# A change to a kernel

A Trainium2 kernel in Tile for eight cores. Each change is traced through the code before it is run; then its result is given, and at the end why.

## The inputs

From the reference program:

~~~python
kernel_name = 'mk_audio_tower_d1_tok_audfeat2048_r4_40c506'
~~~

The reference program's inputs, by name, type and shape, before any split over the cores:

~~~text
x: bfloat16 [64, 4096, 1]
L0_tok_W: bfloat16 [512, 128]
L0_tok_b: bfloat16 [512]
L0_attn_Wq: bfloat16 [3, 512, 512]
L0_attn_Wk: bfloat16 [3, 512, 512]
L0_attn_Wv: bfloat16 [3, 512, 512]
L0_attn_fc_w: bfloat16 [512, 512]
L0_attn_fc_b: bfloat16 [512]
L0_ffn_gate_w: bfloat16 [512, 8]
L0_ffn_w1: bfloat16 [8, 512, 448]
L0_ffn_w2: bfloat16 [8, 448, 512]
L0_ffn_w3: bfloat16 [8, 512, 448]
L0_ffn_sw1: bfloat16 [512, 448]
L0_ffn_sw2: bfloat16 [448, 512]
L0_ffn_sw3: bfloat16 [512, 448]
L0_ffn_expert_bias: bfloat16 [8]
~~~

## The kernel

This version passes the check below.

~~~python
from contextlib import ExitStack
import ml_dtypes
import numpy as np
from concourse import bass, mybir
from concourse.dve_ops import TENSOR_MUL_SAT
from concourse.libnrt import get_dma_mask_from_physical
from concourse.libnrt import ArmIdentity
F32 = mybir.dt.float32
BF = mybir.dt.bfloat16
F16 = mybir.dt.float16
AF = mybir.ActivationFunctionType
ALU = mybir.AluOpType
AX = mybir.AxisListType
I32 = mybir.dt.int32
D = 512
NB = 8
NT = 63
T = NB * NT
TP = 2 * NT
NJ = T // TP
H = 3
E = 8
HID = 448
EPS = 1e-5
RA = 32
NBUF = (5, 4)
NCH = [min(4, -(-(2 * 504 // (p + 1) - RA) // 128)) for p in range(8)]
def input_shard_spec():
    return {"x": (("core_a", "core_b", "hbm"), None, None)}
def _consts():
    n = 128
    ident = np.eye(n)
    tri = np.triu(np.ones((n, n)), 1)
    ones = np.ones((n, n))
    ca = np.concatenate([ident, tri, ones], axis=1).astype(np.float16)
    iota = np.broadcast_to(np.arange(T)[None, :], (n, T)).astype(np.float16)
    rowsel = np.zeros((E, E, n), np.float16)
    for e in range(E):
        rowsel[e, e, :] = 1
    blk = np.arange(TP) // NT
    m = np.zeros((2, TP + T))
    m[0, :TP] = blk == 0
    m[1, :TP] = blk == 1
    m[0, TP:] = np.tile(np.where(blk == 1, -1e30, 0.0), NJ)
    m[1, TP:] = np.tile(np.where(blk == 0, -1e30, 0.0), NJ)
    pidx = np.arange(n)[:, None] + n * np.arange(4)[None, :]
    desc = np.broadcast_to(np.arange(E, 0, -1)[None, :], (n, E))
    thr = np.broadcast_to(RA + n * np.arange(4)[None, :], (n, 4))
    cap = np.broadcast_to(TP * np.array([4, 3, 2, 1])[None, :] - RA, (n, 4))
    eidx = np.broadcast_to(np.arange(E)[None, :], (n, E))
    rmod = np.arange(n)[:, None] % RA
    f32 = np.concatenate([pidx, desc, thr, cap, eidx, rmod], axis=1).astype(np.float32)
    sela = np.zeros((E, 2, 4, RA), np.float16)
    for e in range(E):
        sela[e, e // 4, e % 4, :] = 1
    rowsel = np.concatenate([rowsel.reshape(E, -1), sela.reshape(E, -1)], axis=1)
    return ca, iota, rowsel, m.astype(ml_dtypes.bfloat16), f32
def _ranks():
    by_rank = {}
    for k in range(512):
        a = ArmIdentity(k, n=512)
        by_rank[a.node_id_4, a.logical] = a.pa
    return by_rank
def kernel(tc, ins, outs):
    nc = tc.nc
    v = nc.vector
    x = ins["x"]
    out = outs[0]
    names = ("ca", "iota", "rowsel", "mask", "cf")
    cnp = dict(zip(names, _consts()))
    cdr = {k: nc.inline_tensor(a, name=k + "_d") for k, a in cnp.items()}
    groups = [list(range(8))]
    by_rank = _ranks()
    outf = out[:, :, :].rearrange("(r a) n f -> r (a n) f", r=8)
    with (
        tc.sbuf_pool(name="const", bufs=1) as cp,
        tc.sbuf_pool(name="wts", bufs=NBUF[0]) as wp,
        tc.sbuf_pool(name="act", bufs=1) as ap_,
        tc.sbuf_pool(name="sm", bufs=4) as sm,
        tc.psum_pool(name="acc", bufs=1) as pacc,
        tc.psum_pool(name="pw", bufs=4) as pw,
        ExitStack() as es,
    ):
        def psum(shape, dt=F32):
            return pw.tile(shape, dt, name="pw", tag="w")
        dts = {"ca": F16, "iota": F16, "rowsel": F16, "mask": BF, "cf": F32}
        cs = {k: cp.tile(list(a.shape), dts[k], name=k) for k, a in cnp.items()}
        ident = cs["ca"][:, 0:128]
        tri = cs["ca"][:, 128:256]
        ones = cs["ca"][:, 256:384]
        iota = cs["iota"]
        rowsel = cs["rowsel"][:, 0 : E * 128].rearrange("p (e n) -> p e n", e=E)
        sela = cs["rowsel"][:, E * 128 :].rearrange("p (g n) -> p g n", g=2)
        cbf = cs["mask"]
        c32 = cs["cf"]
        identb = cp.tile([128, 128], BF, name="identb")
        onesb = cp.tile([1, 128], BF, name="onesb")
        mhalf = cp.tile([128, 1], F32, name="mhalf")
        v.memset(mhalf[:], -0.5)
        bias = cp.tile([1, 2, D], BF, name="bias")
        gw = cp.tile([128, 4, E], BF, name="gw")
        ebias = cp.tile([128, E], BF, name="ebias")
        acc = [pacc.tile([128, D], F32, name=f"acc{j}") for j in range(NJ)]
        x2 = ap_.tile([128, NJ, D], F16, name="x2")
        nc.gpsimd.memset(x2[96:128], 0)
        hs = [ap_.tile([128, 4, 512], BF, name=f"h{i}") for i in range(3)]
        Ps = [ap_.tile([128, NJ, T], BF, name=f"P{i}") for i in range(2)]
        PTs = [ap_.tile([128, 4, T + 2], BF, name=f"PT{i}") for i in range(2)]
        PTa = [ap_.tile([128, T + 2], BF, name=f"PTa{i}") for i in range(2)]
        hA = ap_.tile([128, E, 4, RA], BF, name="hA")
        nc.gpsimd.memset(hA[64:128, :, 3, :], 0)
        for t in PTa:
            nc.gpsimd.memset(t[:, T:], 0)
        for t in hs:
            nc.gpsimd.memset(t[:], 0)
        for t in Ps:
            nc.gpsimd.memset(t[96:128], 0)
        for t in PTs:
            nc.gpsimd.memset(t[:, :, T:], 0)
        x2T = ap_.tile([128, 4, T], F16, name="x2T")
        def acc_add(j, lhsT, rhs):
            nc.tensor.matmul(acc[j][0 : lhsT.shape[-1], :], lhsT, rhs, start=False, stop=True, skip_group_check=True)
        def layernorm(dst, j):
            st = sm.tile([TP, 6], F32, name="bst", tag="bst")
            mv = sm.tile([TP, 2], F32, name="bmv", tag="bmv")
            rs = sm.tile([TP, 1], F32, name="brs", tag="brs")
            nm = sm.tile([TP, 1], F32, name="bnm", tag="bnm")
            v.bn_stats(st[:], acc[j][0:TP, :])
            v.bn_aggr(mv[:], st[:])
            nc.gpsimd.tensor_scalar(rs[:], mv[:, 1:2], EPS, None, op0=ALU.add)
            nc.gpsimd.tensor_tensor(rs[:], rs[:], mhalf[0:TP, :], op=ALU.pow)
            v.scalar_tensor_tensor(nm[:], mv[:, 0:1], -1.0, rs[:], op0=ALU.mult, op1=ALU.mult)
            nc.scalar.activation(
                dst[0:TP, j, :], acc[j][0:TP, :], AF.Identity, bias=nm[:], scale=rs[:]
            )
        wpools = [wp]
        nw = [0]
        def wbuf(shape, tag):
            return wpools[nw[0] % sum(NBUF) >= NBUF[0]].tile(shape, BF, name=tag, tag=tag)
        def load_expert(eng, w1, w3, w2):
            gu = wbuf([128, 4, 2 * HID], "gu")
            eng.dma_start(out=gu[:, :, 0:HID], in_=w1)
            eng.dma_start(out=gu[:, :, HID:512], in_=w3[:, :, 384:448])
            eng.dma_start(out=gu[:, :, 512:896], in_=w3[:, :, 0:384])
            dn = wbuf([128, 4, D], "dn")
            nw[0] += 1
            v.memset(dn[64:128, 3, :], 0)
            eng.dma_start(out=dn[:, 0:3, :], in_=w2[0])
            eng.dma_start(out=dn[0:64, 3, :], in_=w2[1])
            return gu, dn
        def expert_src(e):
            if isinstance(e, int) and e < 0:
                w1, w3, w2 = (ins[f"L0_ffn_sw{k}"][:, :].unsqueeze(0) for k in (1, 3, 2))
            else:
                w1, w3, w2 = (ins[f"L0_ffn_w{k}"][bass.ds(e, 1)] for k in (1, 3, 2))
            up = [w.rearrange("o (p c) n -> p (o c) n", c=4) for w in (w1, w3)]
            return (
                *up,
                (
                    w2[:, 0:384, :].rearrange("o (c p) n -> p (o c) n", p=128),
                    w2[:, 384:448, :].rearrange("o p n -> p (o n)"),
                ),
            )
        with tc.sbuf_pool(name="att", bufs=2, side="right") as at:
            early = ExitStack()
            ea = early.enter_context(tc.sbuf_pool(name="early", bufs=1))
            gm = at.tile([128, 8, 2, 2, 128], F16, name="gm", bufs=1)
            gg = at.tile([128, 8, 3, 2, 128], F16, name="gg", bufs=1)
            gmsend = ea.tile([128, 2, 2, 128], F16, name="gmsend", bufs=1)
            ggsend = ea.tile([128, 3, 2, 128], F16, name="ggsend", bufs=1)
            wq = ea.tile([128, 4, D], BF, name="wq", bufs=1)
            wk = ea.tile([128, 4, D], BF, name="wk", bufs=1)
            patchT = ea.tile([128, T + 2], BF, name="patchT", bufs=1)
            tokwT = ea.tile([128, D], BF, name="tokwT", bufs=1)
            xn = ea.tile([TP, NJ, D], F16, name="xn", bufs=1)
            xnT = at.tile([128, 4, T], F16, name="xnT", bufs=1)
            rr = "(p c) e -> p c e"
            with tc.collective(replica_groups=groups, shared_outs=[gm[:], gg[:]], sems=2) as cc:
                xseg = ea.tile([128, NJ, 128], BF, name="xseg", bufs=1)
                tokw = ea.tile([128, 4, 128], BF, name="tokw", bufs=1)
                xa = x[:, :, :]
                v.memset(xseg[96:128, NJ - 1, :], 0)
                nc.sync.dma_start(
                    out=xseg[:, 0:3, :],
                    in_=bass.AP(xa.tensor, 0, [[64, 128], [64 * 128, 3], [1, 128]]),
                )
                nc.scalar.dma_start(
                    out=xseg[0:127, 3, :],
                    in_=bass.AP(xa.tensor, 3 * 64 * 128, [[64, 127], [1, 128]]),
                )
                nc.sync.dma_start(
                    out=tokw[:], in_=ins["L0_tok_W"][:, :].rearrange("(c p) k -> p c k", p=128)
                )
                nc.scalar.dma_start(out=cs["ca"][:], in_=cdr["ca"][:, :])
                nc.scalar.dma_start(out=bias[:, 0, :], in_=ins["L0_tok_b"][:].unsqueeze(0))
                pid = nc.sync.partition_id()
                pa = nc.sync.snap((pid // 4) * 256)
                pb = nc.sync.snap((pid % 4) * 128)
                wqs = [ea.tile([128, 4, 256], BF, name=f"wqs{h}", bufs=1) for h in (1, 2)]
                wvs = [ea.tile([128, 4, 256], BF, name=f"wvs{h}", bufs=1) for h in range(3)]
                wks = [ea.tile([128, 4, 128], BF, name=f"wks{h}", bufs=1) for h in (1, 2)]
                fcs = ea.tile([128, D], BF, name="fcs", bufs=1)
                for h in (1, 2):
                    nc.sync.dma_start(
                        out=wqs[h - 1][:],
                        in_=ins["L0_attn_Wq"][h].rearrange(rr, c=4)[:, :, bass.ds(pa, 256)],
                    )
                    nc.sync.dma_start(
                        out=wks[h - 1][:],
                        in_=ins["L0_attn_Wk"][h].rearrange(rr, c=4)[:, :, bass.ds(pb, 128)],
                    )
                nc.scalar.dma_start(out=wq[:], in_=ins["L0_attn_Wq"][0].rearrange(rr, c=4))
                nc.scalar.dma_start(out=wk[:], in_=ins["L0_attn_Wk"][0].rearrange(rr, c=4))
                nc.sync.dma_start(out=fcs[:], in_=ins["L0_attn_fc_w"][bass.ds(pb, 128), :])
                for h in range(3):
                    nc.sync.dma_start(
                        out=wvs[h][:],
                        in_=ins["L0_attn_Wv"][h].rearrange(rr, c=4)[:, :, bass.ds(pa, 256)],
                    )
                nc.sync.dma_start(out=cbf[:], in_=cdr["mask"][:, :])
                nc.sync.dma_start(out=bias[:, 1, :], in_=ins["L0_attn_fc_b"][:].unsqueeze(0))
                v.memset(patchT[:, T:], 0)
                v.tensor_copy(identb[:], ident)
                v.tensor_copy(onesb[:], ones[0:1, :])
                pt = psum([128, NJ, 128], BF)
                for j in range(NJ):
                    nc.tensor.transpose(pt[:, j, :], xseg[:, j, :], identb[:])
                v.tensor_copy(
                    patchT[:, 0:T].rearrange("p (b n) -> p b n", n=NT),
                    pt[:].rearrange("p j (b n) -> p (j b) n", n=64)[:, :, 0:NT],
                )
                pt2 = psum([128, 4, 128], BF)
                for c in range(4):
                    nc.tensor.transpose(pt2[:, c, :], tokw[:, c, :], identb[:])
                nc.scalar.copy(tokwT[:], pt2[:].rearrange("p c f -> p (c f)"))
                for j in range(NJ):
                    nc.tensor.matmul(
                        acc[j][:], patchT[:, j * TP : j * TP + 128], tokwT[:], start=True, stop=False
                    )
                    nc.tensor.matmul(acc[j][:], onesb[:], bias[:, 0, :], start=False, stop=True)
                    layernorm(xn, j)
                def part(dst, lw, rw, scale):
                    p = psum([128, 2, 128])
                    for i in range(2):
                        for dc in range(4):
                            nc.tensor.matmul(
                                p[:, i, :], lw[:, dc, i * 128 : (i + 1) * 128], rw[:, dc, :],
                                start=dc == 0, stop=dc == 3,
                            )
                    v.tensor_scalar(dst, p[:], scale, None, op0=ALU.mult)
                def gather(k, dst, src):
                    inc = cc.remote_dma_broadcast_einops(
                        dst[:].rearrange("p r a b c -> p r (a b c)"),
                        src[:].rearrange("p a b c -> p (a b c)"),
                        remote_sem=cc.sems[k], repeat="R p f -> S p R f",
                    )
                    return inc
                for m in range(2):
                    part(gmsend[:, m], wqs[m], wks[m], 1.0)
                inc0 = gather(0, gm, gmsend)
                for j in range(NJ):
                    p = psum([128, 4, TP], F16)
                    for c in range(4):
                        nc.tensor.transpose(
                            p[:, c, :], xn[:, j, c * 128 : (c + 1) * 128], ident[0:TP, 0:TP]
                        )
                    v.tensor_copy(xnT[:, :, j * TP : (j + 1) * TP], p[:])
                fcT = ea.tile([128, 4, 128], BF, name="fcT", bufs=1)
                p = psum([128, 4, 128], BF)
                for dc in range(4):
                    nc.tensor.transpose(p[:, dc, :], fcs[:, dc::4], identb[:])
                v.tensor_copy(fcT[:], p[:])
                for h in range(3):
                    part(ggsend[:, h], wvs[h], fcT, 1.0 / H)
                inc1 = gather(1, gg, ggsend)
                M0 = at.tile([128, 4, D], F16, name="M0", bufs=1)
                for c in range(4):
                    p = psum([128, D])
                    for dc in range(4):
                        nc.tensor.matmul(
                            p[:], wq[:, dc, c * 128 : (c + 1) * 128], wk[:, dc, :],
                            start=dc == 0, stop=dc == 3,
                        )
                    nc.scalar.copy(M0[:, c, :], p[:])
                scale = 1.0 / float(np.sqrt(np.float32(D)))
                def Mw(h, ec, c):
                    if h == 0:
                        return M0[:, ec, c * 128 : (c + 1) * 128]
                    return gm[:, (ec // 2) * 4 + c, h - 1, ec % 2, :]
                def Gw(h, ec):
                    a = (ec // 2) * 4
                    return gg[:, a : a + 4, h, ec % 2, :]
                def scores(h):
                    QT = at.tile([128, 4, T], F16, name="QT")
                    for c in range(4):
                        p = psum([128, T])
                        for ec in range(4):
                            nc.tensor.matmul(
                                p[:], Mw(h, ec, c), xnT[:, ec, :], start=ec == 0, stop=ec == 3
                            )
                        v.tensor_scalar(QT[:, c, :], p[:], scale, None, op0=ALU.mult)
                    s = psum([TP, NJ, TP])
                    nc.tensor.matmul(
                        s[:].rearrange("p j n -> p (j n)"), cbf[0:2, 0:TP], cbf[0:2, TP:],
                        start=True, stop=False,
                    )
                    for j in range(NJ):
                        js = slice(j * TP, (j + 1) * TP)
                        for ec in range(4):
                            nc.tensor.matmul(
                                s[:, j, :], xnT[:, ec, js], QT[:, ec, js],
                                start=False, stop=(ec == 3 and j == NJ - 1),
                            )
                    nmx = sm.tile([TP, NJ], F32, name="nmx", tag="nmx")
                    den = sm.tile([TP, NJ], F32, name="den", tag="den")
                    v.tensor_reduce(nmx[:], s[:], axis=AX.X, op=ALU.max, negate=True)
                    w = at.tile([TP, NJ, TP], F16, name="w")
                    for j in range(NJ):
                        nc.scalar.activation(
                            w[:, j, :], s[:, j, :], AF.Exp, bias=nmx[:, j : j + 1],
                            accum_out=den[:, j : j + 1],
                        )
                    rec = sm.tile([TP, NJ], F32, name="rec", tag="rec")
                    v.reciprocal(rec[:], den[:])
                    return w, rec
                def values(h, wr, then=None):
                    w, rec = wr
                    V = at.tile([TP, NJ, D], F16, name="V")
                    for j in range(NJ + 1):
                        if j < NJ:
                            p = psum([TP, D])
                            for ec in range(4):
                                nc.tensor.matmul(
                                    p[:].rearrange("p (a b) -> p a b", a=4),
                                    xnT[:, ec, j * TP : (j + 1) * TP], Gw(h, ec),
                                    start=ec == 0, stop=ec == 3,
                                )
                            nc.scalar.mul(V[:, j, :], p[:], rec[:, j : j + 1])
                        if j:
                            acc_add(j - 1, w[:, j - 1, :], V[:, j - 1, :])
                            if then:
                                then(j - 1)
                wr0 = scores(0)
                cc.wait_inc(cc.sems[0], inc0, acquire=[gm[:]])
                wr1 = scores(1)
                cc.wait_inc(cc.sems[1], inc1, acquire=[gg[:]])
            experts = {}
            for nm in ("iota", "rowsel", "cf"):
                nc.sync.dma_start(out=cs[nm][:], in_=cdr[nm][:, :])
            nc.sync.dma_start(
                out=gw[:], in_=ins["L0_ffn_gate_w"][:, :].rearrange("(p c) e -> p c e", c=4)
            )
            nc.sync.dma_start(
                out=ebias[:], in_=ins["L0_ffn_expert_bias"][:].partition_broadcast(128)
            )
            early.close()
            wpools.append(es.enter_context(tc.sbuf_pool(name="wts2", bufs=NBUF[1], reuse_waits="tile")))
            for e in range(-1, E):
                experts[e] = load_expert(nc.sync, *expert_src(e))
            values(0, wr0)
            for j in range(NJ):
                acc_add(j, onesb[:, 0:TP], bias[:, 1, :])
            wr2 = scores(2)
            values(1, wr1)
            values(2, wr2, lambda j: layernorm(x2, j))
            lg = psum([TP, NJ, E])
            for j in range(NJ):
                p = psum([128, 4, TP], F16)
                for c in range(4):
                    nc.tensor.transpose(p[:, c, :], x2[0:TP, j, c::4], ident[0:TP, 0:TP])
                v.tensor_copy(x2T[:, :, j * TP : (j + 1) * TP], p[:])
                for c in range(4):
                    nc.tensor.matmul(
                        lg[:, j, :], x2T[:, c, j * TP : (j + 1) * TP], gw[:, c, :],
                        start=c == 0, stop=c == 3,
                    )
        with (
            tc.sbuf_pool(name="ffn", bufs=2, side="right", reuse_waits="tile") as fp,
            tc.sbuf_pool(name="hold", bufs=1, side="right", reuse_waits="tile") as hp,
        ):
            def sh(ap, reg):
                return ap if reg is None else ap.shape_from_register(reg)
            def hidden(h, gu, src, pc, ac, dc, i):
                def chunk(i):
                    p = psum([128, T])
                    for c in range(4):
                        nc.tensor.matmul(
                            sh(p[:], pc), gu[:, c, i * 128 : (i + 1) * 128], sh(src[:, c, :], pc),
                            start=c == 0, stop=c == 3,
                        )
                    return p
                n = 64 if i == 3 else 128
                g = chunk(i)
                u = g[64:128, :] if i == 3 else chunk(4 + i)[:]
                sg = fp.tile([128, T], BF, name="sg", tag="sg", bufs=3)
                nc.scalar.activation(sh(sg[0:n, :], ac), sh(g[0:n, :], ac), AF.Silu)
                o, a, b = h[0:n, i, 0:T], u, sg[0:n, :]
                if dc is None:
                    v.tensor_tensor(o, a, b, op=ALU.mult)
                else:
                    v.custom_op(
                        TENSOR_MUL_SAT, out=sh(o, dc), in0=sh(a, dc), in1=sh(b, dc),
                        s0=3e38, s1=-3e38,
                    )
            gu_s, dn_s = experts[-1]
            for i in range(2):
                hidden(hs[2], gu_s, x2T, None, None, None, i)
            R = [TP, NJ, E]
            def rt(nm, shape=R, dt=F32):
                return sm.tile(shape, dt, name=nm, tag=nm, bufs=1)
            def bc(a):
                return a[:].unsqueeze(2).to_broadcast(R)
            mx = rt("mx", [TP, NJ])
            v.tensor_reduce(mx[:], lg[:], axis=AX.X, op=ALU.max)
            ls = rt("ls")
            v.tensor_tensor(ls[:], lg[:], bc(mx), op=ALU.subtract)
            ex = rt("ex")
            nc.scalar.activation(ex[:], ls[:], AF.Exp)
            sden = rt("sden", [TP, NJ])
            v.tensor_reduce(sden[:], ex[:], axis=AX.X, op=ALU.add)
            srec = rt("srec", [TP, NJ])
            v.reciprocal(srec[:], sden[:])
            sc = rt("sc")
            v.tensor_tensor(sc[:], ex[:], bc(srec), op=ALU.mult)
            tt = rt("tt")
            v.tensor_tensor(tt[:], sc[:], ebias[0:TP].unsqueeze(1).to_broadcast(R), op=ALU.add)
            desc = c32[0:TP, 4 : 4 + E].unsqueeze(1).to_broadcast(R)
            sels = []
            for k in range(2):
                m = rt(f"m{k}", [TP, NJ])
                v.tensor_reduce(m[:], tt[:], axis=AX.X, op=ALU.max)
                eq = rt(f"eq{k}")
                v.tensor_tensor(eq[:], tt[:], bc(m), op=ALU.is_equal)
                v.tensor_tensor(eq[:], eq[:], desc, op=ALU.mult)
                v.tensor_reduce(m[:], eq[:], axis=AX.X, op=ALU.max)
                s1 = rt(f"s{k}")
                v.tensor_tensor(s1[:], desc, bc(m), op=ALU.is_equal)
                sels.append(s1)
                if k == 0:
                    v.scalar_tensor_tensor(tt[:], s1[:], -1e30, tt[:], op0=ALU.mult, op1=ALU.add)
            sel = rt("sel")
            v.tensor_tensor(sel[:], sels[0][:], sels[1][:], op=ALU.add)
            selb = rt("selb", R, F16)
            v.tensor_copy(selb[:], sel[:])
            rk = psum([TP, NJ, E])
            nc.tensor.matmul(
                rk[:].rearrange("p j e -> p (j e)"), tri[0:TP, 0:TP],
                selb[:].rearrange("p j e -> p (j e)"), start=True, stop=False,
            )
            for j in range(NJ - 1):
                for j2 in range(j + 1, NJ):
                    nc.tensor.matmul(
                        rk[:, j2, :], ones[0:TP, 0:TP], selb[:, j, :], start=False,
                        stop=(j == NJ - 2),
                    )
            ct = psum([TP, E])
            for j in range(NJ):
                nc.tensor.matmul(
                    ct[:], ones[0:TP, 0:TP], selb[:, j, :], start=j == 0, stop=j == NJ - 1
                )
            rm = rt("rm")
            v.scalar_tensor_tensor(rm[:], rk[:], 1.0, sel[:], op0=ALU.add, op1=ALU.mult)
            v.tensor_scalar(rm[:], rm[:], -1.0, None, op0=ALU.add)
            rm16 = rt("rm16", R, F16)
            v.tensor_copy(rm16[:], rm[:])
            PA = fp.tile([TP, NJ, E, RA], BF, name="PA", bufs=1)
            for j in range(NJ):
                RP = [TP, E, RA]
                v.tensor_tensor(
                    PA[:, j], iota[0:TP, 0:RA].unsqueeze(1).to_broadcast(RP),
                    rm16[:, j, :].unsqueeze(2).to_broadcast(RP), op=ALU.is_equal,
                )
                v.tensor_tensor(
                    PA[:, j], PA[:, j], sc[:, j, :].unsqueeze(2).to_broadcast(RP), op=ALU.mult
                )
            for i in range(2, 4):
                hidden(hs[2], gu_s, x2T, None, None, None, i)
            xgA = fp.tile([128, 4, E * RA], BF, name="xgA", bufs=1)
            for c2 in range(2):
                p = psum([128, 2, E * RA])
                for i in range(2):
                    for j in range(NJ):
                        nc.tensor.matmul(
                            p[:, i, :], x2[0:TP, j, 2 * c2 + i :: 4],
                            PA[:, j].rearrange("p e r -> p (e r)"),
                            start=j == 0, stop=j == NJ - 1,
                        )
                nc.scalar.copy(xgA[:, 2 * c2 : 2 * c2 + 2, :], p[:])
            def rank_rows(src):
                prT = psum([E, NJ, TP], F16)
                for j in range(NJ):
                    nc.tensor.transpose(prT[:, j, :], src[:, j, :], ident[0:TP, 0:TP])
                rT = fp.tile([E, T], F16, name="rT", tag="rT")
                v.tensor_copy(rT[:], prT[:].rearrange("e j n -> e (j n)"))
                return rT
            def packed_hidden(e):
                G = psum([128, 2, 7, RA])
                for q in range(2):
                    gu = experts[e + q][0]
                    for i in range(7):
                        for c in range(4):
                            nc.tensor.matmul(
                                G[:, q, i, :], gu[:, c, i * 128 : (i + 1) * 128],
                                xgA[:, c, (e + q) * RA : (e + q + 1) * RA],
                                start=c == 0, stop=c == 3,
                            )
                sg = fp.tile([128, 2, 4, RA], BF, name="sgA", tag="sgA")
                nc.scalar.activation(sg[:, :, 0:3, :], G[:, :, 0:3, :], AF.Silu)
                nc.scalar.activation(sg[0:64, :, 3, :], G[0:64, :, 3, :], AF.Silu)
                v.tensor_tensor(
                    hA[:, e : e + 2, 0:3, :], G[:, :, 4:7, :], sg[:, :, 0:3, :], op=ALU.mult
                )
                v.tensor_tensor(
                    hA[0:64, e : e + 2, 3, :], G[64:128, :, 3, :], sg[0:64, :, 3, :], op=ALU.mult
                )
            YT = {}
            def packed_down(e):
                g = e // 4
                if g not in YT:
                    YT[g] = psum([128, 4, 4, RA])
                for q in range(e % 4, e % 4 + 2):
                    dn = experts[4 * g + q][1]
                    for dc in range(4):
                        for k in range(4):
                            nc.tensor.matmul(
                                YT[g][:, dc, q, :], dn[:, k, dc * 128 : (dc + 1) * 128],
                                hA[:, 4 * g + q, k, :], start=k == 0, stop=k == 3,
                            )
            YA = {}
            def packed_rows(g):
                ysb = fp.tile([128, 4, 128], BF, name="ysb", tag="ysb")
                nc.scalar.copy(ysb[:], YT[g][:].rearrange("p d q r -> p d (q r)"))
                p = psum([128, 4, 128], BF)
                for dc in range(4):
                    nc.tensor.transpose(p[:, dc, :], ysb[:, dc, :], identb[:])
                YA[g] = fp.tile([128, D], BF, name="YA", tag="YA")
                v.tensor_copy(YA[g][:], p[:].rearrange("p d n -> p (d n)"))
            def packed_combine(g):
                for j in range(NJ):
                    acc_add(j, PTa[g][:, j * TP : j * TP + 128], YA[g][:])
            RS = [TP, E, E]
            cts = rt("cts", [TP, 2, E])
            key = rt("key", [TP, E])
            gt = rt("gt", RS)
            pos = rt("pos", [TP, E])
            oh = rt("oh", RS)
            eidx = c32[0:TP, 20 : 20 + E]
            desc8 = c32[0:TP, 4 : 4 + E]
            v.tensor_copy(cts[:, 0, :], ct[:])
            v.tensor_copy(cts[:, 1, :], eidx)
            v.scalar_tensor_tensor(key[:], cts[:, 0, :], 8.0, desc8, op0=ALU.mult, op1=ALU.add)
            v.tensor_tensor(
                gt[:], key[:].unsqueeze(1).to_broadcast(RS), key[:].unsqueeze(2).to_broadcast(RS),
                op=ALU.is_gt,
            )
            v.tensor_reduce(pos[:], gt[:], axis=AX.X, op=ALU.add)
            v.tensor_tensor(
                oh[:], pos[:].unsqueeze(1).to_broadcast(RS), eidx.unsqueeze(2).to_broadcast(RS),
                op=ALU.is_equal,
            )
            def by_size(nm, src, n):
                tmp = rt(nm + "t", [TP, n, E, E])
                o = rt(nm, [TP, n, E])
                for a in range(n):
                    v.tensor_tensor(
                        tmp[:, a], src[:, a, :].unsqueeze(1).to_broadcast(RS), oh[:], op=ALU.mult
                    )
                v.tensor_reduce(o[:], tmp[:], axis=AX.X, op=ALU.add)
                return o
            cp_ = by_size("cp", cts, 2)
            idxi = rt("idxi", [1, E], I32)
            v.tensor_copy(idxi[:], cp_[0:1, 1, :])
            R8 = [1, E, 4]
            wid = rt("wid", [1, E, 8], F32)
            widi = rt("widi", [1, E, 8], I32)
            wrow = rt("wrow", [1, 2, E], F32)
            wrowi = rt("wrowi", [1, 2 * E], I32)
            cs_ = cp_[0:1, 0, :]
            v.tensor_scalar(wrow[:, 0, :], cs_, float(-RA), 1.0, op0=ALU.add, op1=ALU.max)
            v.tensor_scalar(wrow[:, 1, :], cs_, float(RA), float(D - 1), op0=ALU.is_gt, op1=ALU.mult)
            v.tensor_scalar(wrow[:, 1, :], wrow[:, 1, :], 1.0, None, op0=ALU.add)
            v.tensor_tensor(
                wid[:, :, 0:4], cs_.unsqueeze(2).to_broadcast(R8),
                c32[0:1, 12:16].unsqueeze(1).to_broadcast(R8), op=ALU.is_gt,
            )
            v.tensor_scalar(
                wid[:, :, 0:4], wid[:, :, 0:4], float(D - 1), 1.0, op0=ALU.mult, op1=ALU.add
            )
            v.tensor_tensor(
                wid[:, :, 4:8], wrow[:, 0, :].unsqueeze(2).to_broadcast(R8),
                c32[0:1, 16:20].unsqueeze(1).to_broadcast(R8), op=ALU.min,
            )
            v.tensor_copy(wid[:, :, 4:5], wid[:, :, 0:1])
            v.tensor_copy(wid[:, :, 0:1], wrow[:, 0, :].unsqueeze(2))
            v.tensor_copy(widi[:], wid[:])
            v.tensor_copy(wrowi[:], wrow[:].rearrange("o a e -> o (a e)"))
            rmB = by_size("rmB", rm, NJ)
            v.tensor_scalar(rmB[:], rmB[:], float(-RA), None, op0=ALU.add)
            scB = by_size("scB", sc, NJ)
            rmB16 = rt("rmB16", R, F16)
            v.tensor_copy(rmB16[:], rmB[:])
            big = {}
            def load_big(p):
                e = nc.sync.value_load(idxi[0:1, p : p + 1], min_val=0, max_val=E - 1)
                big[p] = load_expert(nc.sync, *expert_src(e))
            pe_r = [[nc.tensor.alloc_register(f"pw{k}_{i}") for i in range(8)] for k in range(2)]
            act_r = [[nc.scalar.alloc_register(f"aw{k}_{i}") for i in range(4)] for k in range(2)]
            dve_r = [nc.vector.alloc_register(f"dw{i}") for i in range(2 * E)]
            dve_s = [nc.vector.shape_register(i) for i in range(2 * E)]
            nc.vector.load(dve_r, wrowi[0:1, :])
            for i in range(0, 2 * E, 4):
                nc.vector.move_shape(dve_s[i : i + 4], [[(1, q)] for q in dve_r[i : i + 4]])
            def widths(eng, regs, p):
                k = p % 2
                n = len(regs[k])
                eng.load(regs[k], widi[0:1, p, 0:n])
                sr = [eng.shape_register(8 * k + i) for i in range(n)]
                for i in range(0, n, 4):
                    eng.move_shape(sr[i : i + 4], [[(1, q)] for q in regs[k][i : i + 4]])
                return sr
            pe_w, act_w, xgs, ys = {}, {}, {}, {}
            def dispatch(e):
                pe_w[e] = widths(nc.tensor, pe_r, e)
                act_w[e] = widths(nc.scalar, act_r, e)
                P = Ps[e % 2]
                for j in range(NJ):
                    v.tensor_scalar(
                        sh(P[0:TP, j, :], dve_s[e]), sh(iota[0:TP, :], dve_s[e]),
                        rmB[:, j, e : e + 1], scB[:, j, e : e + 1], op0=ALU.is_equal, op1=ALU.mult,
                    )
                xg = fp.tile([128, 4, T], BF, name="xg", tag="xg")
                xgs[e] = xg
                for c in range(4):
                    p = psum([128, T])
                    for k, j in enumerate((3, 2, 1, 0)):
                        w = pe_w[e][0 if k == 0 else 4 + k]
                        nc.tensor.matmul(
                            sh(p[:], w), x2[:, j, c::4], sh(P[:, j, :], w),
                            start=k == 0, stop=k == 3,
                        )
                    nc.scalar.activation(
                        sh(xg[:, c, :], act_w[e][0]), sh(p[:], act_w[e][0]), AF.Copy
                    )
            def slots(e):
                p = psum([128, T])
                nc.tensor.matmul(p[:], rowsel[0:E, e, :], rBT[:], start=True, stop=True)
                rb = fp.tile([128, T], F16, name="rb", tag="rb")
                nc.scalar.copy(rb[:], p[:])
                for i in range(NCH[e]):
                    n0 = i * TP
                    v.tensor_scalar(
                        PTs[e % 2][:, i, n0:T], rb[:, n0:T], c32[:, i : i + 1], None,
                        op0=ALU.is_equal,
                    )
            def chunk_width(e, i):
                if i:
                    return pe_w[e][i], act_w[e][i]
                return (None, None) if e < 2 else (pe_w[e][4], dve_s[E + e])
            def down(e):
                h, dn = hs[e % 2], big[e][1]
                y = fp.tile([128, 4, D], BF, name="y", tag="y")
                ys[e] = y
                for i in range(NCH[e]):
                    p = psum([128, D])
                    r, r2 = chunk_width(e, i)
                    for k in range(4):
                        nc.tensor.matmul(
                            sh(p[:], r), h[:, k, i * 128 : (i + 1) * 128],
                            sh(dn[:, k, :], r), start=k == 0, stop=k == 3,
                        )
                    if i == 0:
                        v.tensor_copy(sh(y[:, i, :], r2), sh(p[:], r2))
                    else:
                        nc.scalar.activation(sh(y[:, i, :], r2), sh(p[:], r2), AF.Copy)
            def combine(e, j):
                for i in range(min(j + 1, NCH[e])):
                    r = chunk_width(e, i)[0]
                    nc.tensor.matmul(
                        sh(acc[j][:], r), PTs[e % 2][:, i, j * TP : j * TP + 128],
                        sh(ys[e][:, i, :], r), start=False, stop=True, skip_group_check=True,
                    )
            for e in range(0, E, 2):
                packed_hidden(e)
                if e == 0:
                    rT = rank_rows(rm16)
                    for g in range(2):
                        p = psum([128, T])
                        nc.tensor.matmul(p[:], sela[0:E, g, :], rT[:], start=True, stop=True)
                        v.tensor_scalar(
                            PTa[g][:, 0:T], p[:], c32[:, 28:29], None, op0=ALU.is_equal
                        )
                    load_big(0)
                    load_big(1)
                else:
                    packed_down(e - 2)
                if e == 4:
                    packed_rows(0)
            rBT = rank_rows(rmB16)
            packed_down(6)
            dispatch(0)
            packed_combine(0)
            packed_rows(1)
            for e in range(E):
                for i in range(4):
                    hidden(hs[e % 2], big[e][0], xgs[e], pe_w[e][0], act_w[e][0], dve_s[e], i)
                if e:
                    for j in range(NJ):
                        combine(e - 1, j)
                else:
                    packed_combine(1)
                slots(e)
                if e + 2 < E:
                    load_big(e + 2)
                if e + 1 < E:
                    dispatch(e + 1)
                down(e)
            ob = hp.tile([TP, NJ, D], BF, name="ob")
            recv = []
            for j in range(NJ):
                recv.append(wbuf([128, 7, D], "gu"))
                nw[0] += 1
            with tc.collective(replica_groups=groups, shared_outs=[r[:] for r in recv], sems=NJ) as cc:
                for j in range(NJ):
                    combine(E - 1, j)
                    for k in range(4):
                        acc_add(j, hs[2][:, k, j * TP : j * TP + 128], dn_s[:, k, :])
                    v.tensor_copy(ob[:, j, :], acc[j][0:TP, :])
                for arm in tc.SwitchCoreId([mybir.EngineType.Pool, mybir.EngineType.SP], n=512):
                    me = arm.logical % 8
                    rank = [by_rank[arm.node_id_4, arm.logical - me + r] for r in range(8)]
                    masks = [get_dma_mask_from_physical(r.phys, rank[0].phys) for r in rank]
                    if me:
                        for j in range(NJ):
                            cc.remote_dma(
                                recv[j][0:TP, me - 1, :], ob[:, j, :], remote_sem=cc.sems[j],
                                pid=rank[0].pnc, routing_id=rank[0].rid, dma_engine_mask=masks[me],
                            )
                        continue
                    cc.wait_entry_barrier(synchronizes=[r[:] for r in recv])
                    for j in range(NJ):
                        js = slice(j * TP, (j + 1) * TP)
                        cc.wait_inc(
                            cc.sems[j], sum(m.bit_count() for m in masks[1:]),
                            acquire=[recv[j][:]],
                        )
                        nc.sync.dma_start(out=outf[0, js, :], in_=ob[:, j, :])
                        nc.sync.dma_start(
                            out=outf[1:8, js, :].rearrange("r p f -> p r f"),
                            in_=recv[j][0:TP],
                        )
~~~

## The check

Each version is built for the chip and then run in the instruction-level simulator with its race detector on. The run must end, and the outputs must be finite and agree with the reference within bounds. A version can fail by a data race, a semaphore race, a deadlock, NaN or inf, wrong values, a read of memory that it has not written, or a refusal by the build. The simulator fills memory that was never written with NaN and refuses most reads of bytes that still belong to an earlier tile. Tile gives a tile its slot at its first write; tiles of one tag take their slots in the order in which the code first writes them, while other ready work may be reordered; a deadlock over slots is found when the kernel is built.

## Change 1, to the kernel above

~~~diff
--- before.py
+++ after.py
@@ -593,6 +593,8 @@
             v.tensor_copy(wid[:, :, 4:5], wid[:, :, 0:1])
             v.tensor_copy(wid[:, :, 0:1], wrow[:, 0, :].unsqueeze(2))
             v.tensor_copy(widi[:], wid[:])
+            cnti = rt("cnti", [1, E], I32)
+            v.tensor_copy(cnti[:], cs_)
             v.tensor_copy(wrowi[:], wrow[:].rearrange("o a e -> o (a e)"))
             rmB = by_size("rmB", rm, NJ)
             v.tensor_scalar(rmB[:], rmB[:], float(-RA), None, op0=ALU.add)
@@ -700,20 +702,32 @@
             dispatch(0)
             packed_combine(0)
             packed_rows(1)
-            for e in range(E):
-                for i in range(4):
-                    hidden(hs[e % 2], big[e][0], xgs[e], pe_w[e][0], act_w[e][0], dve_s[e], i)
-                if e:
+            def passes(ps, fill=None):
+                for e in ps:
+                    if e != ps[0] or e:
+                        dispatch(e)
+                    if e != ps[0]:
+                        down(e - 1)
+                    for i in range(4):
+                        hidden(hs[e % 2], big[e][0], xgs[e], pe_w[e][0], act_w[e][0], dve_s[e], i)
+                    if e == 0:
+                        packed_combine(1)
+                    if e != ps[0]:
+                        for j in range(NJ):
+                            combine(e - 1, j)
+                    slots(e)
+                down(ps[-1])
+            passes((0, 1))
+            more = [
+                nc.values_load(cnti[0:1, p : p + 1], min_val=0, max_val=T) for p in (2, 4)
+            ]
+            for ps, c in zip(((2, 3), (4, 5, 6, 7)), more):
+                with tc.If(c > RA):
+                    for e in ps:
+                        load_big(e)
+                    passes(ps)
                     for j in range(NJ):
-                        combine(e - 1, j)
-                else:
-                    packed_combine(1)
-                slots(e)
-                if e + 2 < E:
-                    load_big(e + 2)
-                if e + 1 < E:
-                    dispatch(e + 1)
-                down(e)
+                        combine(ps[-1], j)
             ob = hp.tile([TP, NJ, D], BF, name="ob")
             recv = []
             for j in range(NJ):
@@ -721,7 +735,7 @@
                 nw[0] += 1
             with tc.collective(replica_groups=groups, shared_outs=[r[:] for r in recv], sems=NJ) as cc:
                 for j in range(NJ):
-                    combine(E - 1, j)
+                    combine(1, j)
                     for k in range(4):
                         acc_add(j, hs[2][:, k, j * TP : j * TP + 128], dn_s[:, k, :])
                     v.tensor_copy(ob[:, j, :], acc[j][0:TP, :])
~~~

### Trace

1. Diff, in order.
 - Hunk 1 adds `cnti`, an I32 `[1, E]` tile from `rt` (pool `sm`, its own tag, bufs=1), filled from `cs_`.
 - Hunk 2 replaces the loop over `e` with `passes(ps)`. It reorders `dispatch`, `down`, `hidden`, `combine` and `slots`. Positions 2-3 and 4-7 run under two `tc.If(c > RA)` blocks. `load_big(e)` for those moves inside. `nc.values_load` reads `cnti[2]` and `cnti[4]`. Each block ends with `combine(ps[-1], j)`.
 - Hunk 3 changes the last combine from `combine(E - 1, j)` to `combine(1, j)`.
 - Touched indirectly: `PTs[e % 2]`, `pe_r[e % 2]`, `hs[e % 2]`, `Ps[e % 2]`, tags `y`, `xg`, `rb`, `gu`, `dn`, and `acc[j]`.

2. `cnti`. `cs_ = cp_[0:1, 0, :]` is `[1, 8]` fp32 in SBUF, written by `by_size("cp", cts, 2)` before the copy. `v.tensor_copy(cnti[:], cs_)` converts to int32, as `idxi` does from the same tile. Counts are at most 504, exact in fp32, and fit `max_val=T`. It costs 32 bytes per partition before padding. Bytes are written before `values_load`, and the dependency is on a Tile tile. Closed.

3. Are the positions sorted, so that one count can gate a group? `pos` counts keys larger than each key, with `key = 8*count + desc`. Position 0 is therefore the largest. If position 2 holds at most 32 tokens, positions 2 to 7 do too, and their first 32 ranks are served by the packed path. Likewise position 4 for 4-7. The gates are sound, and both blocks may be taken together: 4 after 2.

4. First call, `passes((0, 1))`, by hand. At e=0, `e != ps[0] or e` is false, so `dispatch(0)` is not repeated; it was issued above. Next come hidden(0), `packed_combine(1)` and slots(0). At e=1: dispatch(1), down(0), hidden(1), combine(0) for j=0..3, slots(1). After the loop: down(1). So position 1 has `ys[1]` and `PTs[1]` ready, and its combine is still open.

5. Block one, ps=(2, 3). load_big(2) and load_big(3). At e=2: `e != ps[0] or e` is true through `e`, so dispatch(2) runs. `if e != ps[0]` is false, so neither down(1) nor combine(1) is issued. Then hidden(2), slots(2). At e=3: dispatch(3), down(2), hidden(3), combine(2), slots(3), then down(3), then combine(3). No line in the block issues combine(1).

6. Block two, ps=(4, 5, 6, 7). Same pattern: combine(4), (5), (6) in the loop and combine(7) at the end. Every position other than 1 gets one combine before its buffer is reused. Position 1's combine comes only from hunk 3, after both blocks.

7. Does tag `y` deadlock? `y` has bufs=2. y(1) stays live until the last combine, holding one slot. y(0) is free after combine(0). y(2) takes that slot, is read by combine(2) at e=3, and down(3) comes after that. y(3) ends with combine(3) before down(4); combine(4) at e=5 precedes down(5) at e=6. If slots come from a free pool, one slot suffices for all of y(2) to y(7). Is it a strict ring instead? The passing kernel answers: `dn_s`, the first `dn` tile in `wp`, is read at the very end, while big[0] to big[4] pass through the same five-slot tag. A strict ring would already wait on `dn_s`. Free slots are taken, so `y` closes.

8. Weight tags. `nw` is 9 after the experts. big 0-4 use nw 9-13 (index `%9` 0-4, pool `wp`), big 5-7 use 14-16 (pool `wts2`), recv 17 uses `wts2`, and 18-20 use `wp`. In `wp`, `dn` has four rotating slots beside `dn_s`. big[0] to big[3] fill them once experts 0-3 have finished packed_down; big[4] takes big[0]'s after down(0). `wts2` needs three of four slots. No cycle here.

9. `xg` (bufs=2): xg(2) is dispatched after hidden(0); xg(e) is last read in hidden(e), before dispatch(e+2). `Ps` and `hs` have the same parity order: down(e) precedes hidden(e+2), for instance down(1) before hidden(3). `rb` is consumed in slots. These close.

10. Now the late `combine(1, j)`. It reads `PTs[e % 2][:, i, ...]`, that is `PTs[1]`, which is not a pool tile of its own per position but one persistent tile from `ap_`. `slots(e)` writes `PTs[e % 2][:, i, n0:T]` for `i in range(NCH[e])`. Does something keep position 1's map from slots(3), (5) and (7)? Code order puts those writes before the read, and Tile orders the read after them, so there is no race; the read sees the later contents.
 NCH by formula: position 1, ceil((504-32)/128)=4; position 3, ceil(220/128)=2; position 5, ceil(136/128)=2; position 7, ceil(94/128)=1. With both blocks taken, PTs[1] chunk 0 holds position 7's map, chunk 1 position 5's, and chunks 2-3 position 1's own.

11. Would the blocks be taken? There are 504 tokens with two choices each, 1008 assignments over 8 experts, mean 126. For position 2 to hold at most 32, the first two experts must take at least 1008-6*32=816 of 1008. Drawn float inputs make that implausible. At least block one runs, and slots(3) alone already replaces chunks 0 and 1.

12. Consequence: `combine(1, j)` with i=0 uses `chunk_width(1, 0)` = (None, None), so full width 512. It adds `ys[1][:, 0, :]`, the outputs for position 1's ranks 32 onward, into the rows named by another expert's map. Position 1's own tokens of those ranks lose an expert contribution, and other tokens receive a foreign one. With about 100 tokens at stake, the error is the size of an expert output.

13. Registers too: `pe_w[1]` names `pe_r[1]` and its shape registers, rewritten by dispatch(3), (5), (7). Chunks i≥1 then use a later position's widths, which are no larger than position 1's. The columns read of `ys[1]` were written, so no NaN or unwritten read follows; chunks may only be dropped to one column. This adds to the wrong result.

14. Other accesses: acc writes in the blocks and after are all TensorE adds without start, ordered by dependency. Instructions inside the Ifs stay in their blocks. The `If` and `values_load` calls show no operand at odds with the printed code; how the builder lowers them is not printed.

15. Weighing: the stale map in step 10 is met whenever block one is taken, on every schedule, and gives finite values. Slots, weights and races closed. A build refusal around `values_load` or tiles in an `If` remains only a possibility. The forecast is finite but wrong outputs, because position 1's combine is deferred past the overwrites of `PTs[1]`.

Verdict before the run: it gives wrong values (chance of passing: 4 in 100).

### Result

The version deadlocked.

~~~text
concourse.bass_interp.DeadlockException: Deadlock detected!
Tile y_1891 (needed by I-1722, BassTileConditionalBlock from kernel.py::725) is waiting for a slot of tag 'y' (without tag= or offset=, a tile's tag is its name) of pool 'ffn' (bufs=2); only 1 of that tag's slots is held (by y_1669), but this control-flow block can't start until as many are free as its body uses.
If the tiles on a line above must be live at the same time, raise bufs= for their tag or give some of them another tag.
Core 0, ins I-1992, BassTileConditionalBlock from kernel.py::725 deadlocked waiting for instruction I-1980, InstMatmult from kernel.py::669 to complete in instruction I-1992
Core 0, ins I-1992, BassTileConditionalBlock from kernel.py::725 deadlocked waiting for instruction I-1905, InstMatmult from kernel.py::669 to complete in instruction I-1992
Core 0, ins I-1992, BassTileConditionalBlock from kernel.py::725 deadlocked waiting for instruction I-1880, InstMatmult from kernel.py::639 to complete in instruction I-1992
Core 0, ins I-1992, BassTileConditionalBlock from kernel.py::725 deadlocked waiting for instruction I-1792, InstMatmult from kernel.py::639 to complete in instruction I-1992
Core 0, ins I-1992, BassTileConditionalBlock from kernel.py::725 deadlocked waiting for instruction I-1843, InstCustomDveAnt from kernel.py::401 to complete in instruction I-1992
Core 0, ins I-1992, BassTileC
~~~

## Why change 1 failed

Another version passed the same check. Against the failing version:

~~~diff
--- before.py
+++ after.py
@@ -105,7 +105,7 @@
         nc.gpsimd.memset(x2[96:128], 0)
         hs = [ap_.tile([128, 4, 512], BF, name=f"h{i}") for i in range(3)]
         Ps = [ap_.tile([128, NJ, T], BF, name=f"P{i}") for i in range(2)]
-        PTs = [ap_.tile([128, 4, T + 2], BF, name=f"PT{i}") for i in range(2)]
+        PTs = [ap_.tile([128, 4, T + 2], BF, name=f"PT{i}") for i in range(3)]
         PTa = [ap_.tile([128, T + 2], BF, name=f"PTa{i}") for i in range(2)]
         hA = ap_.tile([128, E, 4, RA], BF, name="hA")
         nc.gpsimd.memset(hA[64:128, :, 3, :], 0)
@@ -643,6 +643,8 @@
                     nc.scalar.activation(
                         sh(xg[:, c, :], act_w[e][0]), sh(p[:], act_w[e][0]), AF.Copy
                     )
+            def pt_of(e):
+                return PTs[(0, 1, 2, 0)[e] if e < 4 else 2 * (e % 2)]
             def slots(e):
                 p = psum([128, T])
                 nc.tensor.matmul(p[:], rowsel[0:E, e, :], rBT[:], start=True, stop=True)
@@ -651,7 +653,7 @@
                 for i in range(NCH[e]):
                     n0 = i * TP
                     v.tensor_scalar(
-                        PTs[e % 2][:, i, n0:T], rb[:, n0:T], c32[:, i : i + 1], None,
+                        pt_of(e)[:, i, n0:T], rb[:, n0:T], c32[:, i : i + 1], None,
                         op0=ALU.is_equal,
                     )
             def chunk_width(e, i):
@@ -660,7 +662,8 @@
                 return (None, None) if e < 2 else (pe_w[e][4], dve_s[E + e])
             def down(e):
                 h, dn = hs[e % 2], big[e][1]
-                y = fp.tile([128, 4, D], BF, name="y", tag="y")
+                tag = "y0" if e < 2 else "y"
+                y = fp.tile([128, 4, D], BF, name="y", tag=tag)
                 ys[e] = y
                 for i in range(NCH[e]):
                     p = psum([128, D])
@@ -678,7 +681,7 @@
                 for i in range(min(j + 1, NCH[e])):
                     r = chunk_width(e, i)[0]
                     nc.tensor.matmul(
-                        sh(acc[j][:], r), PTs[e % 2][:, i, j * TP : j * TP + 128],
+                        sh(acc[j][:], r), pt_of(e)[:, i, j * TP : j * TP + 128],
                         sh(ys[e][:, i, :], r), start=False, stop=True, skip_group_check=True,
                     )
             for e in range(0, E, 2):
~~~

The rule comes from the message: a control-flow block "can't start until as many are free as its body uses".

In `passes`, `down(1)` writes `y` for position 1 before the blocks. Its only reader, `combine(1, j)`, now stands after both `If` blocks, in the collective. So `y_1669` is position 1's tile, since position 0's is retired by `combine(0, j)` before the blocks, and it stays held across them. Tag `y` has `bufs=2` from pool `ffn`, which leaves one free slot. A block needs both: in the first, `down(2)` and `down(3)` each write a `y`, and position 2's is retired by `combine(2, j)` only inside the block. The first block therefore waits for a slot that only the later combine can release, and that combine is ordered behind the block through the adds into `acc[j]`.

The repair line `tag = "y0" if e < 2 else "y"` puts positions 0 and 1 under another tag, so `y` is wholly free when a block starts. That cures the deadlock. The third `PTs` tile and `pt_of` cure a separate fault: position 1's slot map, held in `PTs[1]`, would be overwritten by `slots(3)` before `combine(1, j)`.

On a chip. The build stops while the instructions are being ordered, so no program exists and nothing reaches a chip.

The trace in hindsight. Step 7 went wrong. It asked the right question about `y`, but closed it with "one slot suffices for all of y(2) to y(7)", counting as in straight code, without asking how many slots must be free before an `If` starts. Its ring argument from `dn_s` shows only that free slots are reused, not how a block is admitted. The printed `bufs=2`, the two `down` calls in the first block and `combine(1, j)` moved past both blocks give the count: one held, two wanted. That blocks are scheduled as discrete units was available too; the rule about the slots free at the start itself comes from the message.

Steps 10 to 12 found a true second fault: `PTs[1]` is rewritten before `combine(1, j)` reads it. It was never run in this version, since the build stopped first. The passing version removes it, giving position 1 `PTs[1]` alone. Step 13 is also true of the code: `pe_w[1]` names registers that `dispatch(3)` reloads. The repair leaves that untouched, and that version passed; no printed line settles why. Step 15's ranking put these values ahead of a build-time stop.

To carry over. When straight code is moved into an `If` under Tile, count for each tag the tiles held across the block that its body does not use, plus the tiles that the body uses (at most `bufs`), against `bufs`; reuse inside the body does not lower the need at its start. Do the same for persistent buffers indexed by parity whose last reader moves past the block.
